# A change to a kernel

A Trainium2 kernel in raw Bass. Each change is traced through the code before it is run; then its result is given, and at the end why.

## The inputs

From the reference program:

~~~python
kernel_name = 'mk_dlrm_tower_d1_rec_r8_9929d6'
~~~

The reference program's inputs, by name, type and shape:

~~~text
dense_ctx: float32 [1024, 16]
ids: int32 [1024, 32]
tbl_0: float32 [12500, 32]
tbl_1: float32 [1250, 32]
tbl_2: float32 [125000, 32]
tbl_3: float32 [12500, 32]
tbl_4: float32 [12500, 32]
tbl_5: float32 [12500, 32]
tbl_6: float32 [1000, 32]
tbl_7: float32 [125000, 32]
tbl_8: float32 [125000, 32]
tbl_9: float32 [12500, 32]
tbl_10: float32 [1000, 32]
tbl_11: float32 [1000, 32]
tbl_12: float32 [1000, 32]
tbl_13: float32 [1000, 32]
tbl_14: float32 [1000, 32]
tbl_15: float32 [1250, 32]
tbl_16: float32 [125000, 32]
tbl_17: float32 [1250, 32]
tbl_18: float32 [1000, 32]
tbl_19: float32 [125000, 32]
tbl_20: float32 [125000, 32]
tbl_21: float32 [125000, 32]
tbl_22: float32 [1000, 32]
tbl_23: float32 [1250, 32]
tbl_24: float32 [1250, 32]
tbl_25: float32 [12500, 32]
tbl_26: float32 [1250, 32]
tbl_27: float32 [1250, 32]
tbl_28: float32 [1000, 32]
tbl_29: float32 [1000, 32]
tbl_30: float32 [1000, 32]
tbl_31: float32 [1250, 32]
W_top1: float32 [145, 512]
b_top1: float32 [512]
W_top2: float32 [512, 256]
b_top2: float32 [256]
W_top3: float32 [256, 1]
L0_rec_W0: float32 [128, 1024]
L0_rec_b0: float32 [128]
L0_rec_W1: float32 [128, 2048]
L0_rec_b1: float32 [128]
L0_rec_W2: float32 [1, 2048]
L0_rec_b2: float32 [1]
~~~

## The kernel

This version passes the check below.

~~~python
from contextlib import ExitStack
import concourse.bass as bass
from concourse import mybir
F32 = mybir.dt.float32
F32R = mybir.dt.float32r
I32 = mybir.dt.int32
ALU = mybir.AluOpType
ACT = mybir.ActivationFunctionType
AX_X = mybir.AxisListType.X
P = 128
BANK = 512
BATCH, FIELDS, DIM = 1024, 32, 32
HID = 64
CHUNK = 1024
ROWS = CHUNK // DIM
CHUNKS = BATCH * DIM // CHUNK
QUADS = P // FIELDS
PART = CHUNK // QUADS
GATHERS = PART // DIM
ROLLS = 4
H_ROLL = 16
UNROLL = 4
PAIR = 2
PAIRS0 = ROLLS // PAIR
PAIRS1 = ROLLS
RING = 3
SPLIT_RING = 2
PLAIN_U, PLAIN_B = (1,), 3
DENSE = 16
TOP1, TOP2 = 512, 256
M1, M2 = TOP1 // P, TOP2 // P
def x_shift(quad, b):
    return ROLLS * quad + b
def first0(c):
    return (c - 1) * (PAIRS0 + PAIRS1) + PAIRS0 if not isinstance(c, int) or c > 0 else 0
def first1(c):
    return c * (PAIRS0 + PAIRS1) + PAIRS0 + (0 if is_last(c) else PAIRS0)
def slot0(c):
    return first0(c) % RING if isinstance(c, int) else first0(1) % RING
def slot1(c):
    return first1(c) % RING if isinstance(c, int) else first1(1) % RING
def is_plain(u, b):
    return u in PLAIN_U and b == PLAIN_B
def splits_before(group, u, b):
    in_group = [not is_plain(v, k) for v in range(UNROLL) for k in range(PAIRS1)]
    return group * sum(in_group) + sum(in_group[:u * PAIRS1 + b])
def is_last(c):
    return isinstance(c, int) and c == CHUNKS - 1
def not_first(c, n=1):
    return not isinstance(c, int) or c >= n
assert (PAIRS0 + PAIRS1) % RING == 0 and PAIRS1 % SPLIT_RING == 0
def build_tower(nc, gather_ids, row_base, table, w0, w0_swapped, w1_whole, w1_split, w2, b0, b1, b2,
                dense_t, wt1a, wt1b, bt1, wt2, bt2, wt3, out):
    with ExitStack() as ctx:
        def sb(name, shape, dt=F32):
            return ctx.enter_context(nc.sbuf_tensor(name, shape, dt))
        def psum(name, cols):
            return ctx.enter_context(nc.psum_tensor(name, [P, cols], F32))
        def sem(name):
            return ctx.enter_context(nc.semaphore(name))
        x_dram = nc.dram_tensor("x_dram", [CHUNKS, 2, FIELDS, CHUNK], F32).ap()
        w0_sb = sb("w0_sb", [P, ROLLS, P])
        w16_sb = sb("w16_sb", [P, QUADS, P], F32R)
        w1_plain = sb("w1_plain", [P, PAIR, P])
        w1_sb = sb("w1_sb", [P, PAIRS1 * PAIR, P])
        w1_hi = sb("w1_hi", [P, PAIRS1 * PAIR, P], F32R)
        w1_lo = sb("w1_lo", [P, PAIRS1 * PAIR, P], F32R)
        w2_sb = sb("w2_sb", [P, QUADS, HID])
        b0_sb = sb("b0_sb", [P, 1])
        b1_sb = sb("b1_sb", [P, 1])
        b2_sb = sb("b2_sb", [P, 1])
        half_ones = sb("half_ones", [P, FIELDS])
        wt1a_sb = sb("wt1a_sb", [P, TOP1])
        wt1b_sb = sb("wt1b_sb", [P, TOP1])
        wt2_sb = sb("wt2_sb", [P, M1, TOP2])
        wt3_sb = sb("wt3_sb", [P, M2])
        bt1_sb = sb("bt1_sb", [P, M1])
        bt2_sb = sb("bt2_sb", [P, M2])
        ids_sb = sb("ids_sb", [P, CHUNKS * GATHERS], I32)
        base_sb = sb("base_sb", [P, UNROLL * GATHERS], I32)
        rows_sb = sb("rows_sb", [P, UNROLL * GATHERS], I32)
        table_warm = sb("table_warm", [P, 1])
        gathered = sb("gathered", [P, UNROLL, PART])
        x_part = sb("x_part", [P, 2, PART])
        x_part16 = sb("x_part16", [P, 2, PART])
        x_base = sb("x_base", [P, 2, CHUNK])
        x_roll = sb("x_roll", [P, 2, ROLLS, CHUNK])
        h_roll = sb("h_roll", [P, 2, ROLLS, CHUNK])
        raw16 = sb("raw16", [P, PART])
        hi16 = sb("hi16", [P, PART], F32R)
        lo16 = sb("lo16", [P, PART], F32R)
        prod = sb("prod", [P, RING, PAIR, CHUNK])
        raw = sb("raw", [P, PAIR, CHUNK])
        prod_hi = sb("prod_hi", [P, SPLIT_RING, PAIR, CHUNK], F32R)
        prod_lo = sb("prod_lo", [P, SPLIT_RING, PAIR, CHUNK], F32R)
        direct = sb("direct", [P, 2, CHUNK])
        h2 = sb("h2", [P, 2, BANK])
        h2v = sb("h2v", [P, UNROLL, BANK])
        z2_sb = sb("z2_sb", [P, BANK])
        z2_sum = sb("z2_sum", [P, CHUNKS // UNROLL * (BANK // DIM)])
        top_a = sb("top_a", [P, BATCH])
        top_b = sb("top_b", [P, BATCH])
        w0_swap = h2v[:, 0, :].rearrange("p (t n) -> p t n", n=P)
        w16_raw = h2v[:, 1, :].rearrange("p (t n) -> p t n", n=P)
        w1_raw = h2v[:, 2:4, :].rearrange("p a (t n) -> p (a t) n", n=P)
        w16_swap = z2_sb[:, :].rearrange("p (t n) -> p t n", n=P)
        w16_rest = h2[:, 0, :].rearrange("p (t n) -> p t n", n=P)
        mlp1 = h_roll[:, 0, :, :]
        mlp2 = x_roll[:, 0, 0:M2, :]
        y_sb = direct[0:1, 0, :]
        z0_ps = psum("z0_ps", CHUNK)
        z1_ps = psum("z1_ps", CHUNK)
        v_ps = psum("v_ps", BANK)
        z2_ps = psum("z2_ps", BANK)
        mlp_ps = psum("mlp_ps", 2 * BANK)
        mlp_banks = [t[:, k * BANK:(k + 1) * BANK] for t in (z0_ps, z1_ps, mlp_ps) for k in range(2)]
        ids_loaded = sem("ids_loaded")
        rows_made = sem("rows_made")
        gather_done = [sem(f"gather_done{u}") for u in range(UNROLL)]
        x_stored = [sem(f"x_stored{s}") for s in range(2)]
        x_base_loaded = [sem(f"x_base_loaded{s}") for s in range(2)]
        x_part_loaded = [sem(f"x_part_loaded{s}") for s in range(2)]
        x_roll_loaded = [[sem(f"x_roll_loaded{s}_{b}") for b in range(ROLLS)] for s in range(2)]
        w0_loaded = sem("w0_loaded")
        w1_loaded = sem("w1_loaded")
        biases_loaded = sem("biases_loaded")
        mlp_loaded = sem("mlp_loaded")
        w16_loaded = sem("w16_loaded")
        w0_ready = sem("w0_ready")
        w16_summed = sem("w16_summed")
        w16_hi_ready = sem("w16_hi_ready")
        w16_rest_ready = sem("w16_rest_ready")
        w16_rest_placed = sem("w16_rest_placed")
        w16_ready = sem("w16_ready")
        w1_hi_ready = sem("w1_hi_ready")
        w1_ready = sem("w1_ready")
        ones_zeroed = sem("ones_zeroed")
        ones_ready = sem("ones_ready")
        top_b_zeroed = sem("top_b_zeroed")
        raw16_ready = sem("raw16_ready")
        hi16_ready = sem("hi16_ready")
        lo16_ready = sem("lo16_ready")
        prod_ready = sem("prod_ready")
        prod_used = sem("prod_used")
        raw_ready = sem("raw_ready")
        hi_ready = sem("hi_ready")
        lo_ready = sem("lo_ready")
        split_used = sem("split_used")
        v_done = sem("v_done")
        z2_done = sem("z2_done")
        h1_ready = sem("h1_ready")
        h1_rolled = [[sem(f"h1_rolled{s}_{a}") for a in range(1, ROLLS)] for s in range(2)]
        direct0_ready = sem("direct0_ready")
        direct1_ready = sem("direct1_ready")
        h2_ready = sem("h2_ready")
        h2v_ready = sem("h2v_ready")
        direct_summed = sem("direct_summed")
        z2_relu = sem("z2_relu")
        z2_summed = sem("z2_summed")
        z2_row = sem("z2_row")
        mlp_done = sem("mlp_done")
        mlp_relu = sem("mlp_relu")
        y_ready = sem("y_ready")
        y_stored = sem("y_stored")
        def wait(eng, s, value):
            if not isinstance(value, int) or value > 0:
                eng.wait_ge(s, value)
        def settled(eng, value):
            return value if isinstance(value, int) else eng.snap(eng.to_reg(value))
        def over_chunks(eng, step):
            groups = CHUNKS // UNROLL
            for u in range(UNROLL):
                step(u, u, 0)
            with eng.Fori(1, groups - 1) as group:
                for u in range(UNROLL):
                    step(group * UNROLL + u, u, group)
            for u in range(UNROLL):
                step((groups - 1) * UNROLL + u, u, groups - 1)
        def rows_of_z2(eng, half):
            eng.wait_ge(z2_summed, CHUNKS // UNROLL)
            row = top_b[0:1, :].rearrange("p (g u h r) -> p u h g r", u=UNROLL, h=2, r=BANK // DIM)
            for u in range(UNROLL):
                p = FIELDS * u + half
                eng.dma_start(row[:, u, half, :, :], z2_sum[p:p + 1, :].rearrange("p (g r) -> p g r", r=BANK // DIM)
                              ).then_inc(z2_row, 16)
        block = ctx.enter_context(nc.Block())
        @block.gpsimd
        def _(pool):
            nc.gpsimd.memset(half_ones[:, :], 0.0).then_inc(ones_zeroed, 1)
            pool.wait_ge(ones_zeroed, 1)
            nc.gpsimd.memset(half_ones[0:HID, 0:1], 1.0).then_inc(ones_ready, 1)
            nc.gpsimd.memset(half_ones[HID:P, 1:2], 1.0).then_inc(ones_ready, 1)
            pool.wait_ge(ids_loaded, 32)
            pool.wait_ge(ones_ready, 2)
            def gather_group(group):
                cols = UNROLL * GATHERS
                made = settled(pool, group + 1)
                for u in range(UNROLL):
                    wait(pool, gather_done[u], 16 * GATHERS * group)
                    if not isinstance(group, int):
                        pool.wait_ge(x_stored[u % 2], 16 * (group * UNROLL + u - UNROLL - u % 2 + 2))
                nc.gpsimd.tensor_tensor(rows_sb[:, :], ids_sb[:, bass.ds(group * cols, cols)], base_sb[:, :],
                                        ALU.add).then_inc(rows_made, 1)
                pool.wait_ge(ids_loaded, 32)
                pool.wait_ge(rows_made, made)
                for u in range(UNROLL):
                    for g in range(GATHERS):
                        col = u * GATHERS + g
                        nc.gpsimd.indirect_dma_start(
                            gathered[:, u, g * DIM:(g + 1) * DIM], None, table,
                            bass.IndirectOffsetOnAxis(ap=rows_sb[:, col:col + 1], axis=0),
                        ).then_inc(gather_done[u], 16)
            gather_group(0)
            with pool.Fori(1, CHUNKS // UNROLL) as group:
                gather_group(group)
        @block.sync
        def _(sp):
            def store_x(c, u):
                at = c * (2 * FIELDS * CHUNK)
                sp.wait_ge(gather_done[u], 16 * GATHERS * ((c - u) // UNROLL + 1) if isinstance(c, int)
                           else (c - u) * (16 * GATHERS // UNROLL) + 16 * GATHERS)
                for copy in range(2):
                    to = bass.AP(x_dram.tensor, at + copy * (FIELDS * CHUNK),
                                 [[PART, QUADS], [CHUNK, FIELDS], [1, PART]])
                    sp.dma_start(to, gathered[:, u, :]).then_inc(x_stored[u % 2], 16)
            def load_x(c, u):
                s = u % 2
                at = c * (2 * FIELDS * CHUNK)
                reuses = not_first(c, 2)
                stored = settled(sp, 16 * (c - s + 2))
                if reuses:
                    before = settled(sp, c - 1)
                    products0_before = settled(sp, first0(c - 2) + PAIRS0)
                    products1_before = [settled(sp, first1(c - 2) + b + 1) for b in range(ROLLS)]
                sp.wait_ge(x_stored[s], stored)
                if reuses:
                    sp.wait_ge(v_done, before)
                    sp.wait_ge(raw16_ready, before)
                    sp.wait_ge(prod_ready, products0_before)
                sp.dma_start(x_base[:, s, :], bass.AP(x_dram.tensor, at, [[0, QUADS], [CHUNK, FIELDS], [1, CHUNK]])
                             ).then_inc(x_base_loaded[s], 16)
                for b in range(ROLLS):
                    if reuses:
                        sp.wait_ge(prod_ready, products1_before[b])
                    src = bass.AP(x_dram.tensor, at + x_shift(0, b) * CHUNK,
                                  [[x_shift(1, 0) * CHUNK, QUADS], [CHUNK, FIELDS], [1, CHUNK]])
                    sp.dma_start(x_roll[:, s, b, :], src).then_inc(x_roll_loaded[s][b], 16)
                    if b == PAIR - 1:
                        sp.dma_start(x_part[:, s, :], bass.AP(x_dram.tensor, at,
                                                              [[PART, QUADS], [CHUNK, FIELDS], [1, PART]])
                                     ).then_inc(x_part_loaded[s], 16)
                        sp.dma_start(x_part16[:, s, :], bass.AP(x_dram.tensor, at + FIELDS // 2 * CHUNK,
                                                                [[PART, QUADS], [CHUNK, FIELDS], [1, PART]])
                                     ).then_inc(x_part_loaded[s], 16)
            def step(c, u, group):
                store_x(c, u)
                load_x(c, u)
            sp.dma_start(ids_sb[:, :], gather_ids).then_inc(ids_loaded, 16)
            over_chunks(sp, step)
            sp.wait_ge(top_b_zeroed, 1)
            rows_of_z2(sp, 1)
        @block.vector
        def _(dve):
            nc.vector.memset(top_b[:, :], 0.0).then_inc(top_b_zeroed, 1)
            dve.wait_ge(w0_loaded, 32)
            nc.vector.tensor_tensor(w0_sb[:, :, :], w0_sb[:, :, :], w0_swap, ALU.add).then_inc(w0_ready, 1)
            dve.wait_ge(w16_loaded, 32)
            nc.vector.tensor_tensor(w16_raw, w16_raw, w16_swap, ALU.add).then_inc(w16_summed, 1)
            dve.wait_ge(w16_summed, 1)
            nc.vector.tensor_copy(w16_sb[:, :, :], w16_raw).then_inc(w16_hi_ready, 1)
            dve.wait_ge(w16_hi_ready, 1)
            nc.vector.tensor_tensor(w16_rest, w16_raw, w16_sb[:, :, :], ALU.subtract).then_inc(w16_rest_ready, 1)
            def twice(ap):
                return ap.unsqueeze(1).to_broadcast([P, PAIR, CHUNK])
            def whole(n, slot, in0, in1):
                wait(dve, prod_used, n - RING + 1)
                nc.vector.tensor_tensor(prod[:, slot % RING, :, :], in0, in1, ALU.mult).then_inc(prod_ready, 1)
            def products0(c, u):
                s = u % 2
                dve.wait_ge(x_part_loaded[s], (c - s + 2) * 16)
                wait(dve, lo16_ready, c)
                nc.vector.tensor_tensor(raw16[:, :], x_part[:, s, :], x_part16[:, s, :], ALU.mult
                                        ).then_inc(raw16_ready, 1)
                dve.wait_ge(x_base_loaded[s], (c - s + 2) * 8)
                for k in range(PAIRS0):
                    for b in range(k * PAIR, (k + 1) * PAIR):
                        dve.wait_ge(x_roll_loaded[s][b], (c - s + 2) * 8)
                    whole(first0(c) + k, slot0(c) + k, twice(x_base[:, s, :]), x_roll[:, s, k * PAIR:(k + 1) * PAIR, :])
                    if k == 0:
                        dve.wait_ge(hi16_ready, c + 1)
                        nc.vector.tensor_tensor(lo16[:, :], raw16[:, :], hi16[:, :], ALU.subtract
                                                ).then_inc(lo16_ready, 1)
            def split_product(c, u, group, b):
                for a in range(PAIR, ROLLS):
                    dve.wait_ge(h1_rolled[u % 2][a - 1], (c - u % 2 + 2) * 16)
                before_plain = is_plain(u, b - 1) if b else is_plain((u - 1) % UNROLL, PAIRS1 - 1)
                wait(dve, split_used if before_plain else lo_ready, c * PAIRS1 + b)
                nc.vector.tensor_tensor(raw[:, :, :], h_roll[:, u % 2, PAIR:2 * PAIR, :], twice(x_roll[:, u % 2, b, :]),
                                        ALU.mult).then_inc(lo_ready if is_plain(u, b) else raw_ready, 1)
            def split_rest(c, u, group, b):
                slot = b % SPLIT_RING
                if is_plain(u, b):
                    return
                dve.wait_ge(hi_ready, splits_before(group, u, b) + 1)
                nc.vector.tensor_tensor(prod_lo[:, slot, :, :], raw[:, :, :], prod_hi[:, slot, :, :],
                                        ALU.subtract).then_inc(lo_ready, 1)
            def layer2(c, u, group):
                dve.wait_ge(v_done, c + 1)
                dve.wait_ge(h2_ready, 2 * (c + 1))
                wait(dve, z2_done, group)
                nc.vector.tensor_tensor(h2v[:, u, :], v_ps[:, :], h2[:, u % 2, :], ALU.mult).then_inc(h2v_ready, 1)
            def sum_direct(c, u):
                dve.wait_ge(direct0_ready, c + 1)
                dve.wait_ge(direct1_ready, c + 1)
                nc.vector.tensor_reduce(top_a[:, bass.ds(c * ROWS, ROWS)],
                                        direct[:, u % 2, :].rearrange("p (r d) -> p r d", d=DIM),
                                        AX_X, ALU.add).then_inc(direct_summed, 1)
            def sum_z2(group):
                dve.wait_ge(z2_relu, group + 1)
                cols = BANK // DIM
                nc.vector.tensor_reduce(z2_sum[:, bass.ds(group * cols, cols)],
                                        z2_sb[:, :].rearrange("p (r d) -> p r d", d=DIM),
                                        AX_X, ALU.add).then_inc(z2_summed, 1)
            def step(c, u, group):
                s = u % 2
                if not is_last(c):
                    products0(c + 1, (u + 1) % UNROLL)
                dve.wait_ge(h1_ready, 2 * (c + 1))
                dve.wait_ge(h1_rolled[s][0], (c - s + 2) * 16)
                for b in range(ROLLS):
                    if not (isinstance(c, int) and c == b == 0):
                        split_product(c, u, group, b)
                    whole(first1(c) + b, slot1(c) + b, h_roll[:, s, 0:PAIR, :], twice(x_roll[:, s, b, :]))
                    if (isinstance(c, int) and c == b == 0):
                        split_product(c, u, group, b)
                    if b == 1 and not_first(c):
                        layer2(c - 1, (u - 1) % UNROLL, group if u else group - 1)
                        sum_direct(c - 1, (u - 1) % UNROLL)
                    if b == 2 and u == 1 and not_first(c, UNROLL):
                        sum_z2(group - 1)
                    split_rest(c, u, group, b)
            dve.wait_ge(w16_rest_placed, 16 * QUADS)
            nc.vector.tensor_copy(w16_sb[:, :, :], w16_raw).then_inc(w16_ready, 1)
            products0(0, 0)
            dve.wait_ge(w1_loaded, 64)
            nc.vector.tensor_copy(w1_hi[:, :, :], w1_raw).then_inc(w1_hi_ready, 1)
            dve.wait_ge(w1_hi_ready, 1)
            nc.vector.tensor_tensor(w1_lo[:, :, :], w1_raw, w1_hi[:, :, :], ALU.subtract).then_inc(w1_ready, 1)
            over_chunks(dve, step)
            layer2(CHUNKS - 1, UNROLL - 1, CHUNKS // UNROLL - 1)
            sum_direct(CHUNKS - 1, UNROLL - 1)
            sum_z2(CHUNKS // UNROLL - 1)
        @block.tensor
        def _(pe):
            def mm(*args, **kw):
                return nc.tensor.matmul(*args, **kw)
            def over_banks(ps, weights, tile, start=False, stop=False):
                for j in range(CHUNK // BANK):
                    cols = slice(j * BANK, (j + 1) * BANK)
                    last = mm(ps[:, cols], weights, tile[:, cols], start=start, stop=stop)
                return last
            def whole(ps, n, slot, weights, start=False, stop=False):
                pe.wait_ge(prod_ready, n + 1)
                over_banks(ps, weights[:, 0, :], prod[:, slot % RING, 0, :], start=start)
                return over_banks(ps, weights[:, 1, :], prod[:, slot % RING, 1, :], stop=stop).then_inc(prod_used, 1)
            def split(ps, c, u, b, stop=False):
                pe.wait_ge(lo_ready, c * PAIRS1 + b + 1)
                slot = b % SPLIT_RING
                for k in range(PAIR):
                    if is_plain(u, b):
                        last = over_banks(ps, w1_plain[:, k, :], raw[:, k, :],
                                          stop=stop and k == PAIR - 1)
                        continue
                    t = b * PAIR + k
                    over_banks(ps, w1_hi[:, t, :], prod_hi[:, slot, k, :])
                    over_banks(ps, w1_hi[:, t, :], prod_lo[:, slot, k, :])
                    last = over_banks(ps, w1_lo[:, t, :], prod_hi[:, slot, k, :], stop=stop and k == PAIR - 1)
                return last.then_inc(split_used, 1)
            def layer0(c, u):
                wait(pe, h1_ready, 2 * c)
                wait(pe, direct0_ready, c)
                whole(z0_ps, first0(c), slot0(c), w0_sb[:, 0:PAIR, :], start=True)
                pe.wait_ge(lo16_ready, c + 1)
                for q in range(QUADS):
                    for part in (hi16, lo16):
                        mm(z0_ps[:, q * PART:(q + 1) * PART], w16_sb[:, q, :], part[:, :], start=False, stop=False)
                for k in range(1, PAIRS0):
                    whole(z0_ps, first0(c) + k, slot0(c) + k, w0_sb[:, k * PAIR:(k + 1) * PAIR, :],
                          stop=k == PAIRS0 - 1)
            def layer2_v(c, u):
                wait(pe, h2v_ready, c)
                for q in range(QUADS):
                    half, at = divmod(q * PART, BANK)
                    last = mm(v_ps[half * HID:(half + 1) * HID, at:at + PART], w2_sb[:, q, :],
                              x_part[:, u % 2, :], start=True, stop=True)
                last.then_inc(v_done, 1)
            def layer2_sum(h2v_count, z2_relu_count):
                pe.wait_ge(h2v_ready, h2v_count)
                wait(pe, z2_relu, z2_relu_count)
                for u in range(UNROLL):
                    last = mm(z2_ps[FIELDS * u:FIELDS * (u + 1), :], half_ones[:, :], h2v[:, u, :],
                              start=True, stop=True)
                last.then_inc(z2_done, 1)
            def step(c, u, group):
                if not is_last(c):
                    layer0(c + 1, (u + 1) % UNROLL)
                wait(pe, h2_ready, 2 * c)
                wait(pe, direct1_ready, c)
                for b in range(ROLLS):
                    whole(z1_ps, first1(c) + b, slot1(c) + b, w1_sb[:, b * PAIR:(b + 1) * PAIR, :], start=b == 0)
                    split(z1_ps, c, u, b, stop=b == ROLLS - 1)
                    if b == 1:
                        layer2_v(c, u)
                    if b == 2 and u == 0 and not_first(c):
                        layer2_sum(c, group - 1)
            pe.wait_ge(w0_ready, 1)
            pe.wait_ge(w16_ready, 1)
            layer0(0, 0)
            pe.wait_ge(w1_ready, 1)
            pe.wait_ge(ones_ready, 2)
            over_chunks(pe, step)
            layer2_sum(CHUNKS, CHUNKS // UNROLL - 1)
            halves = BATCH // BANK
            banks = len(mlp_banks)
            def free_bank(n):
                wait(pe, mlp_relu, n - banks + 1)
                return mlp_banks[n % banks]
            def top1_a(n):
                j, m = divmod(n, M1)
                mm(free_bank(n), wt1a_sb[:, m * P:(m + 1) * P], top_a[:, j * BANK:(j + 1) * BANK],
                   start=True, stop=False)
            def top1_b(n):
                j, m = divmod(n, M1)
                mm(mlp_banks[n % banks], wt1b_sb[:, m * P:(m + 1) * P], top_b[:, j * BANK:(j + 1) * BANK],
                   start=False, stop=True).then_inc(mlp_done, 1)
            pe.wait_ge(mlp_loaded, 16 * 7)
            pe.wait_ge(direct_summed, CHUNKS)
            pe.wait_ge(h2_ready, 2 * CHUNKS)
            for n in range(banks):
                top1_a(n)
            pe.wait_ge(z2_row, 16 * 2 * UNROLL)
            for n in range(halves * M1):
                if n >= banks:
                    top1_a(n)
                top1_b(n)
            n = halves * M1
            for j in range(halves):
                pe.wait_ge(mlp_relu, (j + 1) * M1)
                for m in range(M2):
                    to = free_bank(n)
                    for k in range(M1):
                        last = mm(to, wt2_sb[:, k, m * P:(m + 1) * P],
                                  mlp1[:, k, j * BANK:(j + 1) * BANK], start=k == 0, stop=k == M1 - 1)
                    last.then_inc(mlp_done, 1)
                    n += 1
            for j in range(halves):
                pe.wait_ge(mlp_relu, halves * M1 + (j + 1) * M2)
                to = free_bank(n)
                for k in range(M2):
                    last = mm(to[0:1, :], wt3_sb[:, k:k + 1],
                              mlp2[:, k, j * BANK:(j + 1) * BANK], start=k == 0, stop=k == M2 - 1)
                last.then_inc(mlp_done, 1)
                n += 1
        @block.scalar
        def _(act):
            act.dma_start(base_sb[:, :], row_base).then_inc(ids_loaded, 16)
            act.dma_start(b0_sb[:, :], b0).then_inc(biases_loaded, 16)
            act.dma_start(w0_sb[:, :, :], w0[:, 0:ROLLS, :]).then_inc(w0_loaded, 16)
            act.dma_start(w0_swap, w0_swapped[:, 0:ROLLS, :]).then_inc(w0_loaded, 16)
            act.dma_start(w16_raw, w0[:, ROLLS:, :]).then_inc(w16_loaded, 16)
            act.dma_start(w16_swap, w0_swapped[:, ROLLS:, :]).then_inc(w16_loaded, 16)
            act.dma_start(b1_sb[:, :], b1).then_inc(biases_loaded, 16)
            act.dma_start(b2_sb[:, :], b2).then_inc(biases_loaded, 16)
            act.dma_start(w1_raw, w1_split).then_inc(w1_loaded, 16)
            act.dma_start(w1_sb[:, :, :], w1_whole).then_inc(w1_loaded, 16)
            act.dma_start(w1_plain[:, :, :], w1_split[:, PLAIN_B * PAIR:(PLAIN_B + 1) * PAIR, :]).then_inc(w1_loaded, 16)
            act.dma_start(w2_sb[:, :, :], w2).then_inc(w1_loaded, 16)
            act.dma_start(wt1a_sb[:, :], wt1a).then_inc(mlp_loaded, 16)
            act.dma_start(wt1b_sb[:, :], wt1b).then_inc(mlp_loaded, 16)
            act.dma_start(wt2_sb[:, :, :], wt2).then_inc(mlp_loaded, 16)
            act.dma_start(wt3_sb[:, :], wt3).then_inc(mlp_loaded, 16)
            act.dma_start(bt1_sb[:, :], bt1).then_inc(mlp_loaded, 16)
            act.dma_start(bt2_sb[:, :], bt2).then_inc(mlp_loaded, 16)
            act.wait_ge(top_b_zeroed, 1)
            act.dma_start(top_b[1:1 + DENSE, :], dense_t).then_inc(mlp_loaded, 16)
            def relu0(c, u):
                s = u % 2
                act.wait_ge(prod_used, first0(c) + PAIRS0)
                if not_first(c, 2):
                    act.wait_ge(prod_ready, first1(c - 2) + PAIRS1)
                for half in range(2):
                    nc.scalar.activation(h_roll[half * HID:(half + 1) * HID, s, 0, :], z0_ps[0:HID, :], ACT.Relu,
                                         bias=b0_sb[0:HID, :]).then_inc(h1_ready, 1)
                wait(act, direct_summed, c - 1)
                nc.scalar.activation(direct[0:HID, s, :], z0_ps[HID:P, :], ACT.Relu,
                                     bias=b0_sb[HID:P, :]).then_inc(direct0_ready, 1)
                act.wait_ge(h1_ready, 2 * (c + 1))
                for a in range(1, ROLLS):
                    r = H_ROLL * a
                    act.dma_start(h_roll[0:P - r, s, a, :], h_roll[r:P, s, 0, :]).then_inc(h1_rolled[s][a - 1], 16)
                    act.dma_start(h_roll[P - r:P, s, a, :], h_roll[0:r, s, 0, :]).then_inc(h1_rolled[s][a - 1], 16)
            def relu1(c, u):
                s = u % 2
                act.wait_ge(split_used, (c + 1) * PAIRS1)
                wait(act, h2v_ready, c - 1)
                for half in range(2):
                    nc.scalar.activation(h2[half * HID:(half + 1) * HID, s, :],
                                         z1_ps[0:HID, half * BANK:(half + 1) * BANK], ACT.Relu,
                                         bias=b1_sb[0:HID, :]).then_inc(h2_ready, 1)
                nc.scalar.activation(direct[HID:P, s, :], z1_ps[HID:P, :], ACT.Relu,
                                     bias=b1_sb[HID:P, :]).then_inc(direct1_ready, 1)
            def relu2(done, summed):
                act.wait_ge(z2_done, done)
                wait(act, z2_summed, summed)
                nc.scalar.activation(z2_sb[:, :], z2_ps[:, :], ACT.Relu, bias=b2_sb[:, :]).then_inc(z2_relu, 1)
            def round_products(c, u, group, b):
                if is_plain(u, b):
                    return
                act.wait_ge(raw_ready, splits_before(group, u, b) + 1)
                wait(act, split_used, c * PAIRS1 + b + 1 - SPLIT_RING)
                nc.scalar.copy(prod_hi[:, b % SPLIT_RING, :, :], raw[:, :, :]).then_inc(hi_ready, 1)
            def round_pairs16(c):
                act.wait_ge(raw16_ready, c + 1)
                if not_first(c):
                    act.wait_ge(prod_used, first0(c - 1) + PAIRS0)
                nc.scalar.copy(hi16[:, :], raw16[:, :]).then_inc(hi16_ready, 1)
            def step(c, u, group):
                if not is_last(c):
                    round_pairs16(c + 1)
                round_products(c, u, group, 0)
                if not_first(c):
                    relu1(c - 1, (u - 1) % UNROLL)
                round_products(c, u, group, 1)
                if not is_last(c):
                    relu0(c + 1, (u + 1) % UNROLL)
                round_products(c, u, group, 2)
                round_products(c, u, group, 3)
                if u == 0 and not_first(c):
                    relu2(group, group - 1)
            act.wait_ge(biases_loaded, 48)
            nc.scalar.activation(table_warm[:, :], b0_sb[:, :], ACT.Relu)
            act.wait_ge(w16_rest_ready, 1)
            for q in range(QUADS):
                rows = slice(q * FIELDS + FIELDS // 2, (q + 1) * FIELDS)
                act.dma_start(w16_raw[rows, q, :], w16_rest[rows, q, :]).then_inc(w16_rest_placed, 16)
            round_pairs16(0)
            relu0(0, 0)
            over_chunks(act, step)
            relu1(CHUNKS - 1, UNROLL - 1)
            relu2(CHUNKS // UNROLL, CHUNKS // UNROLL - 1)
            rows_of_z2(act, 0)
            act.wait_ge(mlp_loaded, 16 * 7)
            act.wait_ge(prod_ready, first1(CHUNKS - 1) + PAIRS1)
            n = 0
            halves = BATCH // BANK
            for j in range(halves):
                for m in range(M1):
                    act.wait_ge(mlp_done, n + 1)
                    nc.scalar.activation(mlp1[:, m, j * BANK:(j + 1) * BANK],
                                         mlp_banks[n % len(mlp_banks)], ACT.Relu,
                                         bias=bt1_sb[:, m:m + 1]).then_inc(mlp_relu, 1)
                    n += 1
            for j in range(halves):
                for m in range(M2):
                    act.wait_ge(mlp_done, n + 1)
                    nc.scalar.activation(mlp2[:, m, j * BANK:(j + 1) * BANK],
                                         mlp_banks[n % len(mlp_banks)], ACT.Relu,
                                         bias=bt2_sb[:, m:m + 1]).then_inc(mlp_relu, 1)
                    n += 1
            for j in range(halves):
                act.wait_ge(mlp_done, n + 1)
                nc.scalar.copy(y_sb[:, j * BANK:(j + 1) * BANK],
                               mlp_banks[n % len(mlp_banks)][0:1, :]).then_inc(y_ready, 1)
                n += 1
            act.wait_ge(y_ready, halves)
            act.dma_start(out.rearrange("b o -> o b"), y_sb[:, :]).then_inc(y_stored, 16)
            act.wait_ge(y_stored, 16)
def lay_out(inputs):
    import numpy as np
    a = {k: np.asarray(v) for k, v in inputs.items()}
    tables = [a[f"tbl_{f}"] for f in range(FIELDS)]
    first_row = np.cumsum([0] + [t.shape[0] for t in tables[:-1]]).astype(np.int32)
    r = np.arange(P)
    quad, i = r // FIELDS, r % FIELDS
    arrays = {"table": np.concatenate(tables, axis=0)}
    arrays["gather_ids"] = a["ids"].reshape(CHUNKS, QUADS, GATHERS, FIELDS).transpose(1, 3, 0, 2).reshape(P, -1)
    arrays["row_base"] = np.repeat(first_row[i][:, None], UNROLL * GATHERS, axis=1)
    w0 = a["L0_rec_W0"].reshape(P, FIELDS, FIELDS)
    w0_tiles = np.zeros((P, ROLLS + QUADS, P), w0.dtype)
    w0_swapped = np.zeros_like(w0_tiles)
    for b in range(ROLLS):
        j = (i + x_shift(quad, b)) % FIELDS
        w0_tiles[:, b, :] = w0[:, i, j].T
        keep = r[i != j]
        w0_swapped[keep, b, :] = w0[:, j[keep], i[keep]].T
    low = np.arange(FIELDS // 2)
    for q in range(QUADS):
        for rows in (q * FIELDS + low, q * FIELDS + low + FIELDS // 2):
            w0_tiles[rows, ROLLS + q, :] = w0[:, low, low + FIELDS // 2].T
            w0_swapped[rows, ROLLS + q, :] = w0[:, low + FIELDS // 2, low].T
    arrays["w0"], arrays["w0_swapped"] = w0_tiles, w0_swapped
    w1 = a["L0_rec_W1"].reshape(P, HID, FIELDS)
    for name, copies in (("w1_whole", range(0, PAIR)), ("w1_split", range(PAIR, ROLLS))):
        arrays[name] = np.stack([w1[:, (r + H_ROLL * k) % HID, (i + x_shift(quad, b)) % FIELDS].T
                                 for b in range(ROLLS) for k in copies], axis=1)
    w2 = a["L0_rec_W2"].reshape(HID, FIELDS)
    w2_tiles = np.zeros((P, QUADS, HID), w2.dtype)
    for q in range(QUADS):
        w2_tiles[q * FIELDS:(q + 1) * FIELDS, q, :] = w2.T
    arrays["w2"] = w2_tiles
    arrays["b0"], arrays["b1"] = a["L0_rec_b0"][:, None], a["L0_rec_b1"][:, None]
    arrays["b2"] = np.repeat(a["L0_rec_b2"][:, None], P, axis=0)
    arrays["dense_t"] = a["dense_ctx"].T
    arrays["wt1a"] = a["W_top1"][:P]
    arrays["wt1b"] = np.pad(a["W_top1"][P:], ((0, P - 1 - DENSE), (0, 0)))
    arrays["bt1"] = a["b_top1"].reshape(M1, P).T
    arrays["wt2"] = a["W_top2"].reshape(M1, P, TOP2).transpose(1, 0, 2)
    arrays["bt2"] = a["b_top2"].reshape(M2, P).T
    arrays["wt3"] = a["W_top3"].reshape(M2, P).T
    return {k: np.ascontiguousarray(v) for k, v in arrays.items()}
_ORDER = ["gather_ids", "row_base", "table", "w0", "w0_swapped", "w1_whole", "w1_split", "w2", "b0", "b1", "b2",
          "dense_t", "wt1a", "wt1b", "bt1", "wt2", "bt2", "wt3"]
def kernel(**inputs):
    import numpy as _np
    import concourse.bacc as _bacc
    from concourse import mybir as _mybir
    from concourse.bass_utils import run_bass_kernel_spmd as _run
    nc = _bacc.Bacc("TRN2", target_bir_lowering=False, num_devices=1)
    laid = lay_out(inputs)
    arrays, args = {}, []
    for name in _ORDER:
        arrays[f"in_{name}"] = laid[name]
        args.append(nc.dram_tensor(f"in_{name}", laid[name].shape, _mybir.dt.from_np(laid[name].dtype),
                                   kind="ExternalInput").ap())
    out = nc.dram_tensor("out_y", (BATCH, 1), _mybir.dt.from_np(_np.dtype("float32")), kind="ExternalOutput").ap()
    build_tower(nc, *args, out)
    r = _run(nc, [arrays], core_ids=[0])
    return r.results[0]["out_y"]
~~~

## The check

Each version is built for the chip and then run in the instruction-level simulator with its race detector on. The run must end, and the outputs must be finite and agree with the reference within bounds. A version can fail by a data race, a semaphore race, a deadlock, NaN or inf, wrong values, a read of memory that it has not written, or a refusal by the build. The simulator fills memory that was never written with NaN and refuses most reads of bytes that still belong to an earlier tile. The race detector takes semaphore waits and drains, with what follows from them, as order. Queue order serves between TensorE's matmuls and transposes, except in the row-tile case below; on another engine it does not order a compute instruction's write after an earlier compute instruction's read, whatever the distance. It also counts as data races, when nothing orders them, two engines on one PSUM bank and 32-partition quadrant, reads included; two matmuls from different row tiles of one tiling mode into one bank and quadrant; and two Pool instructions in which different Q7 cores both read or both write the same 16 partitions, the cores being counted from each operand's start partition. A wait on an engine's compute instruction covers its earlier compute instructions. Most reads of SBUF or PSUM bytes last written under another tensor's name are refused, padding included.

## Change 1, to the kernel above

~~~diff
--- before.py
+++ after.py
@@ -25,7 +25,7 @@
 PAIRS1 = ROLLS
 RING = 3
 SPLIT_RING = 2
-PLAIN_U, PLAIN_B = (1,), 3
+PLAIN_U, PLAIN_B = (), 3
 DENSE = 16
 TOP1, TOP2 = 512, 256
 M1, M2 = TOP1 // P, TOP2 // P
@@ -333,12 +333,13 @@
                     whole(first1(c) + b, slot1(c) + b, h_roll[:, s, 0:PAIR, :], twice(x_roll[:, s, b, :]))
                     if (isinstance(c, int) and c == b == 0):
                         split_product(c, u, group, b)
+                    split_rest(c, u, group, b)
                     if b == 1 and not_first(c):
+                        sum_direct(c - 1, (u - 1) % UNROLL)
+                    if b == 2 and not_first(c):
                         layer2(c - 1, (u - 1) % UNROLL, group if u else group - 1)
-                        sum_direct(c - 1, (u - 1) % UNROLL)
-                    if b == 2 and u == 1 and not_first(c, UNROLL):
+                    if b == 3 and u == 1 and not_first(c, UNROLL):
                         sum_z2(group - 1)
-                    split_rest(c, u, group, b)
             dve.wait_ge(w16_rest_placed, 16 * QUADS)
             nc.vector.tensor_copy(w16_sb[:, :, :], w16_raw).then_inc(w16_ready, 1)
             products0(0, 0)
@@ -409,9 +410,9 @@
                 for b in range(ROLLS):
                     whole(z1_ps, first1(c) + b, slot1(c) + b, w1_sb[:, b * PAIR:(b + 1) * PAIR, :], start=b == 0)
                     split(z1_ps, c, u, b, stop=b == ROLLS - 1)
-                    if b == 1:
+                    if b == 2:
                         layer2_v(c, u)
-                    if b == 2 and u == 0 and not_first(c):
+                    if b == 3 and u == 0 and not_first(c):
                         layer2_sum(c, group - 1)
             pe.wait_ge(w0_ready, 1)
             pe.wait_ge(w16_ready, 1)
~~~

### Trace

1. The diff in order.
   - `PLAIN_U` becomes `()`. This touches `is_plain`, `splits_before`, `raw`, `prod_hi`/`prod_lo`, `w1_plain`, and semaphores `raw_ready`, `hi_ready`, `lo_ready`, `split_used`.
   - DVE step: `split_rest` moves directly after `whole`. `sum_direct` stays at b=1, `layer2` moves to b=2, and `sum_z2` to b=3.
   - PE step: `layer2_v` moves to b=2 (`v_ps`, `x_part`, `v_done`) and `layer2_sum` to b=3 (`z2_ps`, `h2v`, `z2_done`).

2. Counts with no plain product. `in_group` has 16 true entries, so `splits_before` gives 16·group+4u+b, which equals 4c+b. First trip: `raw_ready`≥1 and `hi_ready`≥1. c=5, b=2: both ≥23. c=31, b=3: both ≥128. DVE increments `raw_ready` once per `split_product`, ACT `hi_ready` once per copy, and DVE `lo_ready` once per `split_rest`. PE waits `lo_ready` 4c+b+1. All agree.

3. Is `raw` overwritten too early? `before_plain` is always false, so `split_product` waits `lo_ready` 4c+b. That means the previous `split_rest` finished, and it had waited on ACT's copy. PE no longer reads `raw`, so both remaining readers are covered.

4. Are the split slots safe? The ACT copy waits `split_used` 4c+b-1. For c=5, b=0 this is 19, so split (4,2), the last user of slot 0, is done. `prod_lo` is written after `hi_ready`, which carries the same order. `w1_hi` and `w1_lo` hold all eight tiles t=0..7, computed before `w1_ready`. `w1_plain` is loaded and merely unread.

5. Can the earlier `split_rest` deadlock? At step c, ACT runs round 0, `relu1(c-1)`, round 1, `relu0(c+1)`, rounds 2 and 3.
   - b=0: round 0 needs `raw_ready` and `split_used` 4c-1 from the previous step.
   - b=1: round 1 comes after `relu1(c-1)`, which needs `split_used` 4c and `h2v_ready` c-2. For c=5 these are 20 and 3; `layer2(2)` ran in step 3.
   - b=2: round 2 comes after `relu0(c+1)`, which waits `direct_summed` c. `sum_direct(c-1)` runs on DVE at b=1, ahead of `split_rest(2)`, and needs only `relu0(c-1)` and `relu1(c-1)`. The possible cycle is absent.
   - `relu0(c+1)` also needs `prod_used` 6c+4, from `layer0(c+1)`, which PE runs at the start of step c.

6. Does the product ring stall? `first1(c)`=6c+4. The b=0, 1, 2 writes need `prod_used` 6c+2, 6c+3, 6c+4, all met by `layer0` in turn. b=3 needs 6c+5, PE's z1 `whole` at b=0, which needs `relu1(c-1)`; already done.

7. Moved `layer2` and `layer2_v`. In step 5 DVE runs `layer2(4)` after `split_rest(5,2)`, waiting `v_done` 5 (PE step 4) and `h2_ready` 10 (`relu1(4)`). PE's `layer2_v(5)` waits `h2v_ready` 5 before overwriting `v_ps`. DVE's `layer2(4)` needs nothing from that PE wait, so no loop closes. `x_part` is refilled by `load_x(7)` only after `v_done` 6, meaning `layer2_v(5)` is done, and that fill is needed only by `products0(7)` in step 6.

8. Does swapping `sum_direct` with `layer2` lose an order? `relu1(k)` writes `h2` slot k%2 after `h2v_ready` k-1, so `layer2(k-2)` has read it. `direct` is guarded by the explicit `direct_summed` wait in `relu0(k)`, before `relu1(k)` on ACT. The `h_roll` guard, `prod_ready first1(c-2) + PAIRS1`, still follows all four `split_product` calls.

9. At c=0, b=0, `split_product` follows `whole`, so `prod_ready` alone does not protect its `x_roll` read. `load_x(2)` also waits `v_done` 1, now behind split (0,2): closed.

10. Group sums. At c=4, DVE b=2 makes `h2v_ready` 4; PE b=3 runs `layer2_sum(4,0)`; ACT ends the step with `relu2(1,0)`; DVE step 5 at b=2 runs `layer2(4,0,1)` needing `z2_done` 1, then b=3 runs `sum_z2(0)` needing `z2_relu` 1. For c=8, `relu2(2,1)` needs `z2_summed` 1, set in step 5. PE's `layer2_sum` also waits `z2_relu` before rewriting `z2_ps`, so engines never share that bank.

11. Tail: `layer2(31)`, `sum_direct(31)` and `sum_z2(7)` are unchanged. PE waits `direct_summed` 32 and `h2_ready` 64 before reusing z0/z1 banks. More products are split into high and low parts, using the same legal operand types; the result does not lose an operand.

12. The riskiest new access is `layer2_v` writing `v_ps` one turn later beside `layer2` reading it. It closes on `wait(pe, h2v_ready, c)` and `dve.wait_ge(v_done, c + 1)`. No wait cycle, stale slot or wrong count was found, so a pass is expected.

Verdict before the run: it passes the check (chance of passing: 93 in 100).

### Result

The version passed the check.

## Why change 1 passed

A near version deadlocked:

~~~text
DeadlockException: Deadlock detected!
simulate(): machine quiescent with 42 timeline(s) still parked — deadlock:
  core 0 I-177: parked on SemWait { wait: SyncWait { sync_type: semaphore, id: 106, ant_name: Some("x_stored0"), wait_mode: sem_ge_reg, wait_value: None, wait_reg: Some("Pool_tmp_173") }, receive_overhead_ns: 8 }
  core 0 I-1785: parked on SemWait { wait: SyncWait { sync_type: semaphore, id: 143, ant_name: Some("lo_ready"), wait_mode: sem_ge_imm, wait_value: Some(7), wait_reg: None }, receive_overhead_ns: 29 }
~~~

From that version to this one:

~~~diff
--- before.py
+++ after.py
@@ -26,5 +26,5 @@
 RING = 3
 SPLIT_RING = 2
-PLAIN_U, PLAIN_B = (2,), 3
+PLAIN_U, PLAIN_B = (), 3
 DENSE = 16
 TOP1, TOP2 = 512, 256
@@ -336,7 +336,7 @@
                     split_rest(c, u, group, b)
                     if b == 1 and not_first(c):
+                        sum_direct(c - 1, (u - 1) % UNROLL)
+                    if b == 2 and not_first(c):
                         layer2(c - 1, (u - 1) % UNROLL, group if u else group - 1)
-                    if b == 2 and not_first(c):
-                        sum_direct(c - 1, (u - 1) % UNROLL)
                     if b == 3 and u == 1 and not_first(c, UNROLL):
                         sum_z2(group - 1)
@@ -411,7 +411,7 @@
                     whole(z1_ps, first1(c) + b, slot1(c) + b, w1_sb[:, b * PAIR:(b + 1) * PAIR, :], start=b == 0)
                     split(z1_ps, c, u, b, stop=b == ROLLS - 1)
-                    if b == 1:
+                    if b == 2:
                         layer2_v(c, u)
-                    if b == 2 and u == 0 and not_first(c):
+                    if b == 3 and u == 0 and not_first(c):
                         layer2_sum(c, group - 1)
             pe.wait_ge(w0_ready, 1)
~~~

The easy place to break is the DVE order around `split_rest`, now ahead of the sums. Its `hi_ready` wait needs ACT's copy; for b=2 that copy follows `relu0(c + 1, ...)`, which executes `wait(act, direct_summed, c - 1)` with its own c, so a step c trip needs `direct_summed` at c. Only `sum_direct(c - 1, ...)` supplies it. Here that call stands under `if b == 1 and not_first(c)`, before `split_rest(c, u, group, 2)` is reached, and its inputs come from `relu0(c-1)` and `relu1(c-1)`, earlier on ACT. So no loop closes.

The near version put `sum_direct` under `b == 2`, after that `split_rest`. At c=1, DVE waits for ACT's copy of b=2, ACT in `relu0(2, 2)` waits `direct_summed` 1, and `sum_direct(0, 0)` is behind DVE's wait. `lo_ready` then stays at 6. The parked `lo_ready` 7 is likely PE in `split` for c=1, b=2 (1·4+2+1); the `x_stored0` wait on Pool is likely a consequence. The message does not print the DVE and ACT waits. In the starting kernel `sum_direct` also ran at b=1, before any b=2 `split_rest`. The rule, that engines run their streams in order and a wait needs its increment to be reachable, comes from the code and the deadlock message.

On a chip. No chip run of this version is shown, and a pass in the simulator leaves that open.

The trace in hindsight. Step 5 decided it: it tested `relu0(c+1)` against `sum_direct(c-1)` and found that the increment comes first.

Step 6, "`first1(c)`=6c+4", is false for c=31: the last chunk gives 6·31+2=188, not 190. Step 6, "all met by `layer0` in turn", is false from c=1 on. Up to c=30 the previous step's last z1 product reaches `prod_used` 6c+2, and `layer0(c+1)` supplies 6c+3 and 6c+4. At c=31 no `layer0` runs, and the z1 products of step 30 reach the 186, 187 and 188 that are needed.

Step 7, "needed only by `products0(7)`", is false: `layer2_v(7)` also reads that `x_part` fill, later.

None of these changes the finding. The pass settles the open doubts about deadlock, the moved `v_ps` and `z2_ps` accesses and the rounding, for the simulator only.

To carry over. When a call on one engine moves past a wait on another engine's work, list every wait that engine meets before that work, and check that none needs the moved call's increment.
